# A change to a kernel

A Trainium2 kernel in Tile for eight cores. Each change is traced through the code before it is run; then its result is given, and at the end why.

## The inputs

From the reference program:

~~~python
kernel_name = 'mk_adaln_d1_jaxref_r4_faec64'
~~~

The reference program's inputs, by name, type and shape, before any split over the cores:

~~~text
L0_attn_x: bfloat16 [4, 1024, 1024]
L0_attn_wq_w: bfloat16 [1024, 1024]
L0_attn_wq_b: bfloat16 [1024]
L0_attn_wk_w: bfloat16 [1024, 256]
L0_attn_wk_b: bfloat16 [256]
L0_attn_wv_w: bfloat16 [1024, 256]
L0_attn_wv_b: bfloat16 [256]
L0_attn_wo_w: bfloat16 [1024, 1024]
L0_attn_wo_b: bfloat16 [1024]
L0_ffn_router_w: bfloat16 [4, 1024]
L0_ffn_A: bfloat16 [4, 16, 1024]
L0_ffn_B: bfloat16 [4, 1024, 16]
L0_c: bfloat16 [4, 1024]
L0_wmod: bfloat16 [1024, 6144]
~~~

## The kernel

This version passes the check below. Parts that the changes do not touch are left out, as marked.

~~~python
import contextlib
import math
import numpy as np
import concourse.bass as bass
import concourse.tile as tile
from concourse import mybir
from concourse.libnrt import PhysicalAddress, get_dma_mask_from_physical, logical_to_physical_core_id
F32 = mybir.dt.float32
F16 = mybir.dt.float16
BF16 = mybir.dt.bfloat16
ALU = mybir.AluOpType
AF = mybir.ActivationFunctionType
AX = mybir.AxisListType
PSUM = bass.MemoryType.PSUM
# ... lines 15 to 17 left out
UNITS = 4
# ... lines 19 to 30 left out
LIGHT = 0.5
LARGE, SMALL, NONE = range(3)
class Jobs:
    def __init__(self):
        self.queue, self.now, self.held, self.closed = [], 0, None, False
    def add(self, name, gen, *behind, kind=LARGE):
        self.queue.append([name, gen, 0, kind, behind])
# ... lines 38 to 74 left out
    def finish(self, name):
        while any(j[0] == name for j in self.queue):
            self.advance(self.held or next(j for j in self.queue if j[0] == name))
    def drain(self):
        while self.queue:
            self.now += 1
            for job in list(self.queue):
                if job in self.queue and self.may_run(job):
                    self.advance(job)
                    while self.held:
                        self.advance(job)
def kernel(tc, ins, outs):
# ... lines 87 to 89 left out
    bq, bk, bv, bo = (ins["L0_attn_w%s_b" % k] for k in "qkvo")
    router, A, B = ins["L0_ffn_router_w"], ins["L0_ffn_A"], ins["L0_ffn_B"]
    out = outs[0][:, :, :].rearrange("b s d -> (b s) d")
    groups = [list(range(8))]
    pool_only = [mybir.EngineType.Pool]
    pid = nc.partition_id()
    batch = pid // 2
    def after(inst, *earlier):
        for e in earlier:
            tc.add_manual_dep(inst.ins, e.ins.name, SYNC_DEP, reason="keeps the DMA queues free for the exchange")
    with (
        tc.sbuf_pool(name="cst", bufs=1) as cst,
        tc.sbuf_pool(name="wrk", bufs=3) as wrk,
        tc.sbuf_pool(name="ppool", bufs=12) as ppool,
        tc.tile_pool(name="psO", bufs=1, space=PSUM) as psO,
        tc.tile_pool(name="psM", bufs=1, space=PSUM) as psM,
        tc.tile_pool(name="dram", bufs=1, space=bass.MemoryType.DRAM) as dram,
        contextlib.ExitStack() as stack,
    ):
        early_cm = tc.tile_pool(name="psE", bufs=6, space=PSUM)
        psE = early_cm.__enter__()
        nc.scalar.preload_act_table_set("natural_log_exp_and_others")
        csb = cst.tile([32, 128], BF16, name="csb")
        nc.sync.dma_start(csb[:], cin[:, :].rearrange("b (c p) -> (b c) p", p=128))
        ident_d = nc.inline_tensor(np.eye(128, dtype=np.float32))
        identf = cst.tile([128, 128], F32, name="identf")
# ... lines 116 to 138 stand in the diff
        mallB = cst.tile([128, 8, 16], F32, name="mallB")
        KT = [cst.tile([128, 2, 512], F16, name="KT%d" % k) for k in range(2)]
        V = [[cst.tile([128, 4, 4, 33], F16, name="V%d%d" % (k, i)) for i in range(2)] for k in range(2)]
        land = dram.tile([3, 8, 128, 1024], BF16, name="land")
# ... lines 143 to 154 stand in the diff
        sil = cst.tile([32, 128], F32, name="sil")
        nc.vector.tensor_scalar(sil[:], csb[:], -80.0, -1.0, ALU.max, ALU.mult)
        nc.scalar.activation(sil[:], sil[:], AF.Exp)
        nc.scalar.activation(sil[:], sil[:], AF.Ln, bias=1.0)
        nc.scalar.activation(sil[:], sil[:], AF.Exp, scale=-1.0)
        ident = cst.tile([128, 128], F16, name="ident")
        nc.vector.tensor_copy(ident[:], identf[:])
        identb = cst.tile([128, 128], BF16, name="identb")
        nc.vector.tensor_copy(identb[:], identf[:])
        silh = cst.tile([32, 128], F16, name="silh")
        nc.vector.tensor_mul(silh[:], sil[:], csb[:])
        tp = psM.tile([128, 32], F16, tag="m", name="tp")
        nc.tensor.transpose(tp[:], silh[:], ident[0:32, 0:32])
        silT = cst.tile([128, 4, 8], F16, name="silT")
        modA = cst.tile([128, 16], F32, name="modA")
        modB = cst.tile([128, 32], F32, name="modB")
        def modulation(wm, nb, mall, sem, mod):
            mps = psM.tile([128, nb, 4], F32, tag="m", name="mps")
# ... lines 173 to 178 left out
            yield
            mloc = cst.tile([128, nb * 4], F32, name="mloc%d" % nb)
            evacs["mod%d" % nb] = nc.vector.tensor_copy(mloc[:], mps[:].rearrange("p j b -> p (j b)"))
            inc = cc.remote_dma_broadcast_einops(mall[:], mloc[:], remote_sem=sem, repeat="R p f -> S p R f")
            cc.wait_inc(sem, inc, acquire=[mall[:]])
            yield
            nc.vector.tensor_copy(
                mod[:], mall[:].rearrange("p r (j b) -> p (r j) b", b=4)[:, :, bass.ds(batch, 1)].rearrange("p n b -> p (n b)")
            )
            yield
        evacs = {}
        sa, ca = modA[:, 0:8], modA[:, 8:16]
        ga, sb, cb, gb = (modB[:, 8 * v : 8 * v + 8] for v in range(4))
        first_mod = modulation(wmA, 2, mallA, s_mod[0], modA)
        hT = [cst.tile([128, 512], F16, name="hT%d" % c) for c in range(8)]
        xh = cst.tile([128, 4, 1024], F16, name="xh", tag="xh_osb")
        tps = [psE.tile([128, 2, 512], F16, tag="e", name="tps%d" % k) for k in range(4)]
        warm = psO.tile([128, 512], F32, tag="o", name="warm")
        stats = [cst.tile([128, 12], F32, name="st%d" % t) for t in range(4)]
        mvs = [cst.tile([128, 4], F32, name="mv%d" % t) for t in range(4)]
        def ln_stats(t):
            nc.vector.bn_stats(stats[t][:, 0:6], xs[:, t, 0:512])
            nc.vector.bn_stats(stats[t][:, 6:12], xs[:, t, 512:1024])
            nc.vector.bn_aggr(mvs[t][:, 0:2], stats[t][:])
            nc.scalar.activation(mvs[t][:, 2:3], mvs[t][:, 1:2], AF.Ln, bias=epsv[:])
            nc.scalar.activation(mvs[t][:, 2:3], mvs[t][:, 2:3], AF.Exp, scale=-0.5)
        def ln_apply(t, on_act):
            mean, rstd, nmr = mvs[t][:, 0:1], mvs[t][:, 2:3], mvs[t][:, 3:4]
            if on_act:
                nc.vector.scalar_tensor_tensor(nmr, mean, -1.0, rstd, ALU.mult, ALU.mult)
                nc.scalar.activation(xh[:, t], xs[:, t], AF.Identity, bias=nmr, scale=rstd)
            else:
                nc.vector.tensor_scalar(xh[:, t], xs[:, t], mean, rstd, ALU.subtract, ALU.mult)
        def turn(t):
            for c in range(8):
                nc.tensor.transpose(tps[c // 2][:, c % 2, t * 128 : (t + 1) * 128], xh[:, t, c * 128 : (c + 1) * 128], ident[:])
# ... lines 215 to 222 stand in the diff
        ln_stats(1)
        ln_apply(0, True)
        next(first_mod)
        next(first_mod)
        ln_apply(1, True)
        turn(0)
        ln_stats(2)
        turn(1)
# ... lines 231 to 237 stand in the diff
        nc.vector.tensor_scalar_add(ca, ca, 1.0)
        ln_apply(3, False)
        turn(3)
        for c in (0, 2, 1, 3, 4, 6, 5, 7):
            src = tps[c // 2][:, c % 2]
            if c // 2 % 2 == 0:
                nc.vector.tensor_scalar(hT[c][:], src, ca[:, c : c + 1], sa[:, c : c + 1], ALU.mult, ALU.add)
            else:
# ... lines 246 to 252 stand in the diff
            nc.gpsimd.memset(V[0][i][:, :, :, 32:33], 1.0)
        QT = cst.tile([128, 8, 512], F16, name="QT")
        wqg = wqs[:].rearrange("p c (i j f d) -> p c i f j d", i=2, j=4, f=4)
        def send_pair(dst, src, sem):
            for arm in tc.SwitchCoreId(pool_only):
                to, n = _peer(arm, (arm.logical % 8) ^ 1)
                assert n == ENGINES_SAME
                cc.remote_dma(dst, src, remote_sem=sem, **to)
            cc.wait_inc(sem, ENGINES_SAME, acquire=[dst])
        def k_proj(i, pool, tag, split=(2, 5)):
            ps = pool.tile([128, 512], F32, tag=tag, name="kps")
            for n, c in enumerate((0, 2, 1, 3, 4, 6, 5, 7)):
                nc.tensor.matmul(ps[:], wks[:, c, i * 128 : (i + 1) * 128], hT[c][:], start=(n == 0), stop=(n == 7))
                if n in split:
                    yield 3.0, 0, True, LARGE
            if i == 0:
                for h in range(2):
                    nc.scalar.activation(KT[0][:, 0, 256 * h : 256 * h + 256], ps[:, 256 * h : 256 * h + 256], AF.Identity, bias=bcol[:, 8:9])
            else:
                nc.vector.tensor_scalar_add(KT[0][:, 1], ps[:], bcol[:, 9:10])
            send_pair(KT[1][:, i], KT[0][:, i], s_k[i])
            yield 2.0, 0, False, NONE
        ordered = {}
        def q_order(g):
            wqp = wrk.tile([128, 8, 128], BF16, name="wqp", tag="wqp", bufs=2)
            nc.vector.tensor_copy(wqp[:].rearrange("p c (j d) -> p c j d", d=32), wqg[:, :, g // 4, g % 4])
            return wqp
        def q_proj(g, pool, tag, split=(2, 5)):
            wqp = ordered.pop(g) if g in ordered else q_order(g)
            ps = pool.tile([128, 512], F32, tag=tag, name="qps")
            for c in range(8):
                nc.tensor.matmul(ps[:], wqp[:, c], hT[c][:], start=(c == 0), stop=(c == 7))
                if c in split:
                    yield 3.0, 0, True, LARGE
            halves = (0, 256, 512) if g == 0 else (0, 512)
            for lo, hi in zip(halves, halves[1:]):
                nc.vector.tensor_scalar_add(QT[:, g, lo:hi], ps[:, lo:hi], bcol[:, g : g + 1])
            yield 2.0, 0, False, NONE
            if g < 7:
                ordered[g + 1] = q_order(g + 1)
            yield 0.0, 0, False, NONE
        def v_proj(i, pool, tag):
            ps = pool.tile([128, 4, 4, 32], F32, tag=tag, name="vps")
            for t in range(4):
                for c in range(8):
                    nc.tensor.matmul(
                        ps[:, t].rearrange("p j d -> p (j d)"), hT[c][:, t * 128 : (t + 1) * 128], wvs[:, c, i * 128 : (i + 1) * 128],
                        start=(c == 0), stop=(c == 7),
                    )
                if t in ((1, 2) if i else (1,)):
                    yield 3.0, 0, True, LARGE
            evacs["v%d" % i] = nc.vector.tensor_add(
                V[0][i][:, :, :, 0:32], ps[:],
                bvb[:, i * 128 : (i + 1) * 128].rearrange("p (j d) -> p j d", d=32).unsqueeze(1).to_broadcast([128, 4, 4, 32]),
            )
            send_pair(V[1][i][:], V[0][i][:], s_v[i])
            yield 2.0, 0, False, NONE
        ordered[0] = q_order(0)
        for gen in (k_proj(0, psE, "e"), q_proj(0, psE, "e")):
            for _ in gen:
                pass
        early_cm.__exit__(None, None, None)
        psS = stack.enter_context(tc.tile_pool(name="psS", bufs=3, space=PSUM, reuse_waits="tile"))
# ... lines 316 to 330 stand in the diff
            after(nc.sync.dma_start(arows[0:64, :], A[:, :, :].rearrange("e r d -> (e r) d")), evacs["mod4"])
            after(nc.sync.dma_start(arows[64:68, :], router[:, :]), evacs["mod4"])
            for e in range(4):
                after(nc.sync.dma_start(bsb[:, :, e], B[e].rearrange("(c p) r -> p c r", p=128)), evacs["mod4"])
        wog = wos[:].bitcast(F16)
        gabc = cst.tile([128, 1024], F16, name="gabc")
        gw = cst.tile([128, 1024], F32, name="gw")
        ART = cst.tile([128, 8, 68], F16, name="ART")
        ARM = cst.tile([128, 8, 68], F16, name="ARM")
        abias = cst.tile([128, 68], F32, name="abias")
        bg = cst.tile([128, 8, 64], F16, name="bg")
        BG = cst.tile([64, 1024], F16, name="BG")
# ... lines 343 to 348 stand in the diff
            next(mod)
            yield 1.0, 0, False, NONE
            late_loads()
# ... lines 352 to 363 stand in the diff
        def gates():
            for hf in range(2):
                ps = psM.tile([128, 512], F32, tag="m", name="gps")
                for k in range(4):
                    c = hf * 4 + k
# ... lines 369 to 375 stand in the diff
        def ffn_weights():
            for hf in range(2):
                ps = psM.tile([128, 4, 68], BF16, tag="m", name="aps")
                for k in range(4):
                    c = hf * 4 + k
                    nc.tensor.transpose(ps[:, k], arows[:, c * 128 : (c + 1) * 128], identb[0:68, 0:68])
                nc.vector.tensor_copy(ART[:, hf * 4 : hf * 4 + 4], ps[:])
                for k in range(4):
# ... lines 384 to 389 stand in the diff
            nc.vector.tensor_copy(abias[:], ps[:])
            yield 1.0, 1, False, NONE
            for c in range(8):
                nc.vector.tensor_scalar(bg[:, c], bsb[:, c].rearrange("p e r -> p (e r)"), gb[:, c : c + 1], 4.0, ALU.mult, ALU.mult)
            yield 1.0, 1, False, LARGE
            ps = psM.tile([64, 8, 128], F16, tag="m", name="bgps")
            for c in range(8):
# ... lines 397 to 402 stand in the diff
        def bank(shape, dtype, name):
            pool, tag = (psS, "s") if late else (psM, "m")
            return pool.tile(shape, dtype, tag=tag, name=name)
        denoms = cst.tile([128, 4, 8, 4], F32, name="denoms")
        ones = cst.tile([128, 1], F32, name="ones")
        nc.gpsimd.memset(ones[:], 1.0)
        count = cst.tile([128, 1], F32, name="count")
        low = cst.tile([128, 128], F32, name="low")
        def share_count():
            r = denoms[:].rearrange("p t g j -> p (t g j)")
            nc.vector.tensor_scalar(low[:], r, SAFE[0], None, ALU.is_ge)
            nc.vector.scalar_tensor_tensor(low[:], r, SAFE[1], low[:], ALU.is_le, ALU.mult, accum_out=count[:])
            inc = cc.remote_dma_broadcast_einops(counts[:], count[:], remote_sem=s_count, repeat="R p f -> S p R f")
            cc.wait_inc(s_count, inc, acquire=[counts[:]])
        def out_of_range(engines):
            ps = bank([1, 8], F32, "cps")
            nc.tensor.matmul(ps[:], ones[:], counts[:].rearrange("p r f -> p (r f)"), start=True, stop=True)
# ... lines 420 to 422 left out
            nc.vector.tensor_scalar(bad[:], total[:], -1.0, 8.0 * 128 * 128, ALU.mult, ALU.add)
            return nc.values_load(
                bad[0:1, 0:1], engines=engines, min_val=0, max_val=8 * 128 * 128,
                skip_runtime_bounds_check_because="it counts some of that many reciprocals",
            )
        def exact(t, g):
            i = g // 4
            for j in range(4):
                rows = slice(32 * j, 32 * j + 32)
                m = wrk.tile([128, 4], F32, name="m", tag="m4", bufs=1)
                pe = wrk.tile([128, 8, 128], BF16, name="pe", tag="pe", bufs=1)
                pT = wrk.tile([128, 8, 128], BF16, name="pT", tag="pT", bufs=1)
                s2 = [bank([128, 512], F32, "s2") for _ in range(2)]
                for k in range(2):
                    nc.tensor.matmul(s2[k][:], QT[rows, g, t * 128 : (t + 1) * 128], KT[k][rows, i, :], start=True, stop=True)
                    nc.vector.reduce_max(m[:, k : k + 1], s2[k][:], axis=AX.X)
                nc.vector.tensor_max(m[:, 2:3], m[:, 0:1], m[:, 1:2])
                nc.vector.tensor_scalar_mul(m[:, 3:4], m[:, 2:3], -scale)
                for k in range(2):
                    nc.scalar.activation(pe[:, 4 * k : 4 * k + 4].rearrange("p a b -> p (a b)"), s2[k][:], AF.Exp, bias=m[:, 3:4], scale=scale)
# ... lines 443 to 457 left out
        def scores(units):
# ... lines 459 to 470 left out
            for h in range(2):
                pt = ppool.tile([128, 2, 512], BF16, tag="p", name="pt")
                nc.scalar.activation(pt[:], sp[h][:], AF.Exp, bias=EXP_SHIFT, scale=scale)
                for u in range(2):
                    ptiles[units[2 * h + u]] = pt[:, u]
        def pv(unit):
            ch, g, kg, j = unit
            kts, tiles = blocks(unit)
            n, t0 = len(tiles), tiles[0]
            whole = 8 * n
            left = pv_left.setdefault((ch, g), whole)
            if left == whole:
                otile[0] = psO.tile([128, n, 4, 33], F32, tag="o", name="ot")
            ot, pt = otile[0], ptiles.pop(unit)
            for k, kt in enumerate(kts):
                for t in range(n):
                    nc.tensor.matmul(
                        ot[:, t, j, :], pt[:, (k * n + t) * 128 : (k * n + t + 1) * 128], V[kt // 4][g // 4][:, kt % 4, j, :],
                        start=(left == whole and k == 0 and t == 0),
                        stop=(left == 1 and k == len(kts) - 1 and t == n - 1),
                    )
            pv_left[ch, g] = left - 1
            if left > 1:
                return False
            den = denoms[:, t0 : t0 + n, g, :].unsqueeze(3)
            nc.vector.tensor_scalar_max(den, ot[:, :, :, 32:33], 1e-37)
            rl = wrk.tile([128, n, 4, 1], F32, name="rl", tag="rl")
            nc.vector.reciprocal(rl[:], den)
            nc.vector.tensor_mul(
                osb[:, t0 : t0 + n, g * 128 : (g + 1) * 128].rearrange("p t (j d) -> p t j d", d=32),
                ot[:, :, :, 0:32], rl[:].to_broadcast([128, n, 4, 32]),
            )
            if (ch, g) in ((2, 3), (2, 5)):
                jobs.add("turn%d" % g, turn_last(range(4) if g == 3 else range(4, 6)), "gates")
            for t in tiles:
                for k, (lo, hi) in enumerate(PARTS[t]):
                    if hi == g + 1:
                        jobs.add("part%d%d" % (t, k), project(t, lo, hi), "gates", "part%d%d" % (t, k - 1))
                        if hi == 8:
                            jobs.add("tail%d" % t, tail(t), "ffn", "part%d%d" % (t, k), kind=NONE)
# ... lines 511 to 517 stand in the diff
            n = hi - lo
            if lo == 0 and t in x1s:
                nc.vector.tensor_add(x1s[t][:], xs[:, t], gw[:])
            elif lo == 0:
                start_residual(t)
            x1 = x1s[t]
            ps = bank([128, n, 128], F16, "otp")
            oT = wrk.tile([128, 4, 128], F16, name="oT", tag="oT")
            for c in range(n):
                nc.tensor.transpose(ps[:, c], osb[:, t, (lo + c) * 128 : (lo + c + 1) * 128], ident[:])
            if late:
                nc.scalar.copy(oT[:, 0:n], ps[:])
            else:
                nc.vector.tensor_copy(oT[:, 0:n], ps[:])
            yield n / 4, 1, False, LARGE
            for nh in range(2):
                cols = slice(nh * 512, (nh + 1) * 512)
                ps = bank([128, 512], F32, "wops")
                for c in range(n):
                    nc.tensor.matmul(ps[:], oT[:, c], wog[:, lo + c, cols], start=(c == 0), stop=(c == n - 1))
                    if c == 1 and n > 2:
                        yield 1.5, 0, True, LARGE
                nc.vector.tensor_add(x1[:, cols], ps[:], x1[:, cols])
                if hi == 8:
                    if not late:
                        yield 2.0, 0, False, NONE
                    nc.vector.bn_stats(sts[t][:, nh], x1[:, cols])
                yield 2.0, 0, False, LARGE
        oT3 = cst.tile([128, 8, 128], F16, name="oT3")
        turned = set()
        def turn_last(gs):
            ps = bank([128, len(gs), 128], F16, "otp")
# ... lines 550 to 571 stand in the diff
            rstd = wrk.tile([128, 1], F32, name="rstd2", tag="rstd2")
# ... lines 573 to 594 stand in the diff
                nc.tensor.matmul(ps[:], hT2[:, c], ARM[:, c], start=(c == 0), stop=(c == 7))
            ml = wrk.tile([128, 72], F32, name="ml", tag="ml")
            nc.vector.memset(ml[:, 68:72], -3.0e38)
# ... lines 598 to 603 stand in the diff
            yield 0.0, 1, False, NONE
            ex = wrk.tile([128, 4], F32, name="ex", tag="ex")
            nc.scalar.activation(ex[:], ml[:, 64:68], AF.Exp, bias=nm[:])
            yield 0.0, 1, False, NONE
            gt = wrk.tile([128, 4, 1], F32, name="gt", tag="gt")
            gs = wrk.tile([128, 1], F32, name="gs", tag="gs")
            nc.vector.scalar_tensor_tensor(
                gt[:].rearrange("p e o -> p (e o)"), ml[:, 64:68], top[:, 1:2], ex[:], ALU.is_ge, ALU.mult, accum_out=gs[:]
            )
            nc.vector.reciprocal(gs[:], gs[:])
            mg = wrk.tile([128, 4, 16], F16, name="mg", tag="mg")
            nc.vector.scalar_tensor_tensor(
                mg[:], ml[:, 0:64].rearrange("p (e r) -> p e r", r=16), gs[:], gt[:].to_broadcast([128, 4, 16]), ALU.mult, ALU.mult
            )
            yield 0.0, 1, False, SMALL
            ps = bank([64, 128], F16, "mgps")
# ... lines 620 to 636 stand in the diff
            sem = s_y[t + (nh or 0)]
            whole = land[t] if nh is None else last[:, nh]
            for arm in tc.SwitchCoreId(pool_only):
                rank = arm.logical % 8
                if rank == 0:
                    cc.wait_inc(sem, 3 * ENGINES_SAME + 4 * ENGINES_CROSS, acquire=[whole])
                else:
                    to, n = _peer(arm, 0)
                    assert n == (ENGINES_SAME if rank < 4 else ENGINES_CROSS)
                    dst = land[t, rank] if nh is None else last[:, nh, rank]
                    cc.remote_dma(dst, ysb[:, t, cols], remote_sem=sem, **to)
            with tc.If(pid == 0):
                nc.sync.dma_start(ov[t, :, 0, cols], ysb[:, t, cols])
                if nh is None:
                    nc.sync.dma_start(ov[t, :, 1:8], land[t, 1:8].rearrange("r p d -> p r d"))
                else:
                    nc.sync.dma_start(ov[t, :, 1:4, cols], last[:, nh, 1:4])
                    nc.scalar.dma_start(ov[t, :, 4:8, cols], last[:, nh, 4:8])
        def send_again():
            for arm in tc.SwitchCoreId(pool_only):
                rank = arm.logical % 8
                if rank == 0:
                    cc.wait_inc(s_again, 4 * (3 * ENGINES_SAME + 4 * ENGINES_CROSS), acquire=[again[:]])
                else:
                    to, n = _peer(arm, 0)
                    for t in range(4):
                        cc.remote_dma(again[t, rank], ysb[:, t], remote_sem=s_again, **to)
            with tc.If(pid == 0):
                for t in range(4):
                    nc.scalar.dma_start(ov[t, :, 0], ysb[:, t])
                    nc.scalar.dma_start(ov[t, :, 1:8], again[t, 1:8].rearrange("r p d -> p r d"))
        jobs = Jobs()
        jobs.add("q1", q_proj(1, psM, "m", (3,)))
        jobs.add("v0", v_proj(0, psO, "o"))
        jobs.add("middle", middle_loads(), "v0", kind=NONE)
        for g in (2, 3):
            jobs.add("q%d" % g, q_proj(g, psM, "m"))
        jobs.add("k1", k_proj(1, psM, "m"))
        jobs.add("v1", v_proj(1, psM, "m"))
        jobs.add("mod", second_modulation(), "v1")
        jobs.add("q4", q_proj(4, psM, "m"), "v1")
        jobs.add("gates", gates(), "mod")
        jobs.add("q5", q_proj(5, psM, "m"), "q4")
# ... lines 680 to 689 stand in the diff
                if g >= 4:
                    jobs.finish("k1")
            scores(step)
            values_first, group_end = jobs.closed and not group_end, False
            if not values_first:
                jobs.first_slot(4.0 if n < 4 else 3.0)
            if n >= 4:
                jobs.finish("v0")
                for _ in range(8 if jobs.spent <= 1 and not values_first else 5):
                    if not units or units[0] not in done:
                        break
                    if units[0][1] == 4:
                        jobs.finish("v1")
                    if group_end := pv(units.pop(0)):
                        break
# ... lines 705 to 726 stand in the diff
                    exact(t, g)
                for gen in (project(t, 0, 4), project(t, 4, 8), tail(t, redo=True)):
                    for _ in gen:
                        pass
            send_again()
~~~

## The check

Each version is built for the chip and then run in the instruction-level simulator with its race detector on. The run must end, and the outputs must be finite and agree with the reference within bounds. A version can fail by a data race, a semaphore race, a deadlock, NaN or inf, wrong values, a read of memory that it has not written, or a refusal by the build. The simulator fills memory that was never written with NaN and refuses most reads of bytes that still belong to an earlier tile. Tile gives a tile its slot at its first write; tiles of one tag take their slots in the order in which the code first writes them, while other ready work may be reordered; a deadlock over slots is found when the kernel is built.

## Change 1, to the kernel above

~~~diff
--- before.py
+++ after.py
@@ -116,23 +116,24 @@
         nc.scalar.dma_start(identf[:], ident_d[:])
         xs = cst.tile([128, 4, 1024], BF16, name="xs")
         xrows = x[0].rearrange("(t p) d -> p t d", p=128)
-        wmA = cst.tile([128, 8, 256], BF16, name="wmA")
-        wmB = cst.tile([128, 8, 512], BF16, name="wmB")
+        wmA = cst.tile([128, 8, 256], BF16, name="wmA", tag="wmA")
+        wmB = cst.tile([128, 8, 512], BF16, name="wmB", tag="wmB")
         wmv = wmod[:, :].rearrange("(c p) n -> p c n", p=128)
         for t in range(2):
             nc.sync.dma_start(xs[:, t], xrows[:, t])
         nc.sync.dma_start(wmA[:], wmv[:, :, bass.ds(pid * 256, 256)])
         for t in range(2, 4):
             nc.sync.dma_start(xs[:, t], xrows[:, t])
-        wks = cst.tile([128, 8, 256], BF16, name="wks")
+        wks = cst.tile([128, 8, 256], BF16, name="wks", tag="wks")
         nc.sync.dma_start(wks[:], wk[:, :].rearrange("(c p) n -> p c n", p=128))
-        brow = cst.tile([10, 128], BF16, name="brow")
+        brow = cst.tile([18, 128], BF16, name="brow")
         for i in range(2):
             nc.gpsimd.dma_start(
                 brow[4 * i : 4 * i + 4, :].rearrange("g (j d) -> g j d", j=4),
                 bq[512 * i : 512 * i + 512].rearrange("(j f d) -> f j d", j=4, f=4),
             )
         nc.gpsimd.dma_start(brow[8:10, :], bk[:].rearrange("(g p) -> g p", p=128))
+        nc.gpsimd.dma_start(brow[10:18, :], bo[:].rearrange("(g p) -> g p", p=128))
         bvb = cst.tile([128, 256], BF16, name="bvb")
         nc.gpsimd.dma_start(bvb[:], bv[:].unsqueeze(0).to_broadcast([128, 256]))
         mallA = cst.tile([128, 8, 8], F32, name="mallA")
@@ -143,12 +144,13 @@
         again = dram.tile([4, 8, 128, 1024], BF16, name="again")
         counts = cst.tile([128, 8, 1], F32, name="counts")
         last = cst.tile([128, 2, 8, 512], BF16, name="last")
+        W2all = cst.tile([128, 8, 4, 68], F16, name="W2all")
         cc = stack.enter_context(tc.collective(
-            replica_groups=groups, sems=13,
-            shared_outs=[mallA[:], mallB[:], KT[1][:], V[1][0][:], V[1][1][:], land[:], last[:], again[:], counts[:]],
+            replica_groups=groups, sems=14,
+            shared_outs=[mallA[:], mallB[:], KT[1][:], V[1][0][:], V[1][1][:], land[:], last[:], again[:], counts[:], W2all[:]],
         ))
         s_mod, s_k, s_v, s_y = cc.sems[0:2], cc.sems[2:4], cc.sems[4:6], cc.sems[6:11]
-        s_count, s_again = cc.sems[11:13]
+        s_count, s_again, s_w2 = cc.sems[11:14]
         stack.enter_context(tc.manual_schedule(engines=set(IN_ORDER)))
         epsv = cst.tile([128, 1], F32, name="epsv")
         nc.vector.memset(epsv[:], 1e-5)
@@ -215,8 +217,8 @@
         def warm_up(t, n):
             for k in range(n):
                 nc.tensor.matmul(warm[:], identb[:], xs[:, t, 0:512], start=True, stop=True)
-        bps = psM.tile([128, 10], BF16, tag="m", name="bps")
-        bcol = cst.tile([128, 10], F32, name="bcol")
+        bps = psM.tile([128, 18], BF16, tag="m", name="bps")
+        bcol = cst.tile([128, 18], F32, name="bcol")
         ln_stats(0)
         nc.vector.tensor_copy(silT[:].rearrange("p b c -> p (b c)"), tp[:])
         warm_up(0, 5)
@@ -231,7 +233,7 @@
         ln_stats(3)
         ln_apply(2, False)
         warm_up(1, 1)
-        nc.tensor.transpose(bps[:], brow[:], identb[0:10, 0:10])
+        nc.tensor.transpose(bps[:], brow[:], identb[0:18, 0:18])
         nc.vector.tensor_copy(bcol[:], bps[:])
         turn(2)
         next(first_mod)
@@ -246,7 +248,7 @@
                 nc.scalar.activation(hT[c][:], src, AF.Identity, bias=sa[:, c : c + 1], scale=ca[:, c : c + 1])
         wqs = cst.tile([128, 8, 1024], BF16, name="wqs")
         wqv = wq[:, :].rearrange("(c p) n -> p c n", p=128)
-        wvs = cst.tile([128, 8, 256], BF16, name="wvs")
+        wvs = cst.tile([128, 8, 256], BF16, name="wvs", tag="wvs")
         after(nc.sync.dma_start(wqs[:, :, 0:512], wqv[:, :, 0:512]), evacs["mod2"])
         after(nc.sync.dma_start(wvs[:], wv[:, :].rearrange("(c p) n -> p c n", p=128)), evacs["mod2"])
         for i in range(2):
@@ -316,15 +318,18 @@
         wos = cst.tile([128, 8, 1024], BF16, name="wos")
         arows = cst.tile([68, 1024], BF16, name="arows")
         bsb = cst.tile([128, 8, 4, 16], BF16, name="bsb")
-        bob = cst.tile([128, 1024], BF16, name="bob")
         def middle_loads():
             after(nc.sync.dma_start(wqs[:, :, 512:1024], wqv[:, :, 512:1024]), evacs["v0"])
             after(nc.sync.dma_start(wmB[:], wmv[:, :, bass.ds(2048 + pid * 512, 512)]), evacs["v0"])
             yield 0.0, 0, False, NONE
         def late_loads():
+            bob = shared["bob"] = cst.tile([128, 1024], BF16, name="bob", tag="wvs")
+            wown = shared["wown"] = cst.tile([128, 1024], BF16, name="wown", tag="wks")
             first = nc.sync.dma_start(bob[:], bo[:].unsqueeze(0).to_broadcast([128, 1024]))
             after(first, evacs["mod4"])
             wov = wo[:, :].rearrange("(cc j f d) n -> j d cc f n", cc=2, j=4, f=4)
+            for j in range(4):
+                after(nc.sync.dma_start(wown[32 * j : 32 * j + 32, :], wov[j, :, bass.ds(pid // 4, 1), bass.ds(pid % 4, 1)].rearrange("d a b n -> d (a b n)")), evacs["mod4"])
             for j in range(4):
                 for i in range(2):
                     after(nc.sync.dma_start(wos[32 * j : 32 * j + 32, 4 * i : 4 * i + 4], wov[j, :, i]), evacs["mod4"])
@@ -343,6 +348,16 @@
         gah = cst.tile([128, 8], F16, name="gah")
         sbh = cst.tile([128, 8], F16, name="sbh")
         sgn = cst.tile([128, 8], F32, name="sgn")
+        gall = cst.tile([128, 8, 4], F32, name="gall")
+        sgall = cst.tile([128, 8, 4], F32, name="sgall")
+        W2 = cst.tile([128, 8, 68], F16, name="W2")
+        w2own = cst.tile([128, 4, 68], F16, name="w2own")
+        gwc = cst.tile([128, 8], F16, name="gwc")
+        gwh = cst.tile([128, 1024], F16, name="gwh")
+        one = cst.tile([128, 1], F16, name="one")
+        nc.gpsimd.memset(one[:], 1.0)
+        base = cst.tile([128, 2, 68], F32, name="base")
+        shared = {}
         def second_modulation():
             mod = modulation(wmB, 4, mallB, s_mod[1], modB)
             next(mod)
@@ -352,12 +367,17 @@
             yield 0.0, 4, False, NONE
             next(mod)
             nc.gpsimd.tensor_scalar_add(cb, cb, 1.0)
-            for g_ in (ga, gb):
-                nc.gpsimd.tensor_scalar(sgn[:], g_, 0.0, 2.0, ALU.is_ge, ALU.mult)
-                nc.gpsimd.tensor_scalar_add(sgn[:], sgn[:], -1.0)
-                nc.gpsimd.tensor_mul(g_, g_, sgn[:])
+            every = mallB[:].rearrange("p r (j b) -> p (r j) b", b=4)
+            nc.gpsimd.tensor_copy(gall[:], every[:, 0:8])
+            for g_, sg in ((ga, sgn[:]), (gb, sgn[:]), (gall[:], sgall[:])):
+                nc.gpsimd.tensor_scalar(sg, g_, 0.0, 2.0, ALU.is_ge, ALU.mult)
+                nc.gpsimd.tensor_scalar_add(sg, sg, -1.0)
+                nc.gpsimd.tensor_mul(g_, g_, sg)
                 nc.gpsimd.tensor_scalar_max(g_, g_, 0.25)
-                nc.gpsimd.tensor_mul(g_, g_, sgn[:])
+                nc.gpsimd.tensor_mul(g_, g_, sg)
+            nc.gpsimd.tensor_mul(gwc[:], ga, bcol[:, 10:18])
+            nc.gpsimd.tensor_scalar_add(sgall[:], every[:, 16:24], 1.0)
+            nc.gpsimd.tensor_mul(gall[:], gall[:], sgall[:])
             nc.gpsimd.tensor_copy(gah[:], ga)
             nc.gpsimd.tensor_copy(sbh[:], sb)
             yield 0.0, 1, False, NONE
@@ -369,7 +389,8 @@
                     nc.tensor.matmul(ps[:, k * 128 : (k + 1) * 128], gah[:, c : c + 1].to_broadcast([128, 128]), ident[:], start=True, stop=True)
                 nc.vector.tensor_copy(gabc[:, hf * 512 : (hf + 1) * 512], ps[:])
                 yield 1.0, 1, False, NONE if hf else LARGE
-            nc.gpsimd.tensor_mul(gw[:], bob[:], gabc[:])
+            nc.gpsimd.tensor_mul(gw[:], shared["bob"][:], gabc[:])
+            nc.gpsimd.tensor_copy(gwh[:], gw[:])
             for c in range(8):
                 nc.vector.tensor_mul(wog[:, c], wos[:, c], gabc[:])
                 yield 0.0, 1, False, NONE
@@ -384,6 +405,10 @@
                     c = hf * 4 + k
                     nc.vector.tensor_scalar_mul(ARM[:, c], ART[:, c], cb[:, c : c + 1])
                 yield 1.0, 1, False, LARGE
+            ARG = shared["ARG"] = cst.tile([128, 8, 4, 68], F16, name="ARG", tag="wmB")
+            nc.gpsimd.tensor_mul(
+                ARG[:], ART[:].unsqueeze(2).to_broadcast([128, 8, 4, 68]), gall[:].unsqueeze(3).to_broadcast([128, 8, 4, 68])
+            )
             ps = psM.tile([128, 68], F32, tag="m", name="abps")
             for c in range(8):
                 nc.tensor.matmul(ps[:], sbh[:, c : c + 1].to_broadcast([128, 128]), ART[:, c], start=(c == 0), stop=(c == 7))
@@ -397,6 +422,38 @@
                 nc.tensor.transpose(ps[:, c], bg[:, c], ident[:])
             nc.vector.tensor_copy(BG[:], ps[:].rearrange("p c q -> p (c q)"))
             yield 2.0, 1, False, NONE
+        def output_to_router():
+            ARG, woT = shared["ARG"], cst.tile([128, 8, 128], BF16, name="woT", tag="wmA")
+            ps = psM.tile([128, 8, 128], BF16, tag="m", name="wtp")
+            for c in range(8):
+                nc.tensor.transpose(ps[:, c], shared["wown"][:, c * 128 : (c + 1) * 128], identb[:])
+            nc.vector.tensor_copy(woT[:], ps[:])
+            yield 2.0, 1, False, LARGE
+            ps = psM.tile([128, 272], F32, tag="m", name="w2ps")
+            for c in range(8):
+                nc.tensor.matmul(ps[:], woT[:, c], ARG[:, c].rearrange("p b n -> p (b n)"), start=(c == 0), stop=(c == 7))
+            nc.vector.tensor_copy(w2own[:].rearrange("p b n -> p (b n)"), ps[:])
+            w2all = W2all[:].rearrange("p r b n -> p r (b n)")
+            inc = cc.remote_dma_broadcast_einops(w2all, w2own[:].rearrange("p b n -> p (b n)"), remote_sem=s_w2, repeat="R p f -> S p R f")
+            cc.wait_inc(s_w2, inc, acquire=[w2all])
+            yield 2.0, 5, False, NONE
+            nc.vector.tensor_copy(W2[:], W2all[:, :, bass.ds(batch, 1)].rearrange("p r a n -> p r (a n)"))
+            yield 0.0, 0, False, NONE
+        def residual_to_router():
+            xT3 = cst.tile([128, 8, 128], BF16, name="xT3", tag="wmA")
+            ps = psM.tile([128, 8, 128], BF16, tag="m", name="xtp")
+            for c in range(8):
+                nc.tensor.transpose(ps[:, c], xs[:, 3, c * 128 : (c + 1) * 128], identb[:])
+            nc.vector.tensor_copy(xT3[:], ps[:])
+            yield 2.0, 1, False, SMALL
+            ps = psM.tile([128, 2, 68], F32, tag="m", name="bsps")
+            for c in range(8):
+                nc.tensor.matmul(ps[:, 0], xT3[:, c], ARM[:, c], start=(c == 0), stop=False)
+                nc.tensor.matmul(ps[:, 0], gwc[:, c : c + 1].to_broadcast([128, 128]), ARM[:, c], start=False, stop=(c == 7))
+            for c in range(8):
+                nc.tensor.matmul(ps[:, 1], one[:].to_broadcast([128, 128]), ARM[:, c], start=(c == 0), stop=(c == 7))
+            nc.vector.tensor_copy(base[:], ps[:])
+            yield 2.0, 0, False, NONE
         scale = 1.0 / math.sqrt(32.0)
         osb = cst.tile([128, 4, 1024], F16, name="osb", tag="xh_osb")
         late, x1s, sts = {}, {}, {}
@@ -511,7 +568,7 @@
             return True
         ysb = cst.tile([128, 4, 1024], BF16, name="ysb")
         def start_residual(t):
-            x1s[t] = wrk.tile([128, 1024], F32, name="x1", tag="x1", bufs=4)
+            x1s[t] = wrk.tile([128, 1024], F32, name="x1", tag="x1", bufs=3)
             sts[t] = wrk.tile([128, 2, 6], F32, name="st2", tag="st2", bufs=4)
             nc.gpsimd.tensor_add(x1s[t][:], xs[:, t], gw[:])
         def project(t, lo, hi):
@@ -550,22 +607,24 @@
             for k, g in enumerate(gs):
                 nc.tensor.transpose(ps[:, k], osb[:, 3, g * 128 : (g + 1) * 128], ident[:])
             dst = oT3[:, gs[0] : gs[-1] + 1]
-            if gs[-1] == 7:
-                nc.scalar.copy(dst, ps[:])
-            else:
-                nc.vector.tensor_copy(dst, ps[:])
+            nc.vector.tensor_copy(dst, ps[:])
             turned.update(gs)
             yield 1.0, 0, False, NONE
-            if 0 in gs:
-                start_residual(3)
-        def project_last(acc, g):
-            if g not in turned:
-                for _ in turn_last(range(g, g + 1)):
-                    pass
-            for nh in range(2):
-                nc.tensor.matmul(acc[:, nh], oT3[:, g], wog[:, g, nh * 512 : (nh + 1) * 512], start=(g == 0), stop=(g == 7))
+        def add_last(nh, gs):
+            cols = slice(nh * 512, (nh + 1) * 512)
+            for g in gs:
+                if g < 0:
+                    nc.tensor.matmul(acc[nh], identb[:], xs[:, 3, cols], start=True, stop=False)
+                    nc.tensor.matmul(acc[nh], ident[:], gwh[:, cols], start=False, stop=False)
+                else:
+                    nc.tensor.matmul(acc[nh], oT3[:, g], wog[:, g, cols], start=False, stop=(g == 7))
+        def mid_last(raw, gs):
+            for g in gs:
+                if g < 0:
+                    nc.tensor.matmul(raw, identf[:], base[:, 0], start=True, stop=False)
+                else:
+                    nc.tensor.matmul(raw, oT3[:, g], W2[:, g], start=False, stop=(g == 7))
         def tail(t, redo=False):
-            final = t == 3 and not redo
             x1 = x1s[t]
             mv = wrk.tile([128, 2], F32, name="mv2", tag="mv2")
             nc.vector.bn_aggr(mv[:], sts[t][:].rearrange("p a b -> p (a b)"))
@@ -573,22 +632,16 @@
             nc.scalar.activation(rstd[:], mv[:, 1:2], AF.Ln, bias=epsv[:])
             nc.scalar.activation(rstd[:], rstd[:], AF.Exp, scale=-0.5)
             yield 0.0, 1, False, NONE
-            xh2 = wrk.tile([128, 1024], F16, name="xh2", tag="xh2")
+            xh2 = wrk.tile([128, 1024], F16, name="xh2", tag="xh2", bufs=2)
             for nh in range(2):
                 cols = slice(nh * 512, (nh + 1) * 512)
                 (nc.gpsimd if t < 2 and not redo else nc.vector).tensor_scalar(xh2[:, cols], x1[:, cols], mv[:, 0:1], rstd[:], ALU.subtract, ALU.mult)
-            if final:
-                share_count()
             yield 0.0, 2 if t < 2 else 1, False, SMALL
             ps = bank([128, 8, 128], F16, "htp")
-            hT2 = wrk.tile([128, 8, 128], F16, name="hT2", tag="hT2")
+            hT2 = wrk.tile([128, 8, 128], F16, name="hT2", tag="hT2", bufs=2)
             for c in range(8):
                 nc.tensor.transpose(ps[:, c], xh2[:, c * 128 : (c + 1) * 128], ident[:])
-            if final:
-                nc.scalar.copy(hT2[:, 0:4], ps[:, 0:4])
-                nc.vector.tensor_copy(hT2[:, 4:8], ps[:, 4:8])
-            else:
-                nc.vector.tensor_copy(hT2[:], ps[:])
+            nc.vector.tensor_copy(hT2[:], ps[:])
             yield 2.0, 1, False, SMALL
             ps = bank([128, 68], F32, "mips")
             for c in range(8):
@@ -598,6 +651,19 @@
             nc.vector.tensor_add(ml[:, 0:68], ps[:], abias[:])
             top = wrk.tile([128, 8], F32, name="top", tag="top")
             yield LIGHT, 0, False, NONE
+            yield from route(ml, top)
+            mgT = turned_mg.pop()
+            yield LIGHT, 0, False, SMALL
+            for nh in range(2):
+                cols = slice(nh * 512, (nh + 1) * 512)
+                ps = bank([128, 512], F32, "dps")
+                nc.tensor.matmul(ps[:], mgT[:], BG[:, cols], start=True, stop=True)
+                nc.vector.tensor_add(ysb[:, t, cols], ps[:], x1[:, cols])
+                yield 1.0, 1, False, NONE if nh else SMALL
+            if not redo:
+                send(t, None)
+        turned_mg = []
+        def route(ml, top):
             nc.vector.max(top[:], ml[:, 64:72])
             nm = wrk.tile([128, 1], F32, name="nm", tag="nm")
             nc.vector.tensor_scalar_mul(nm[:], top[:, 0:1], -1.0)
@@ -620,17 +686,37 @@
             nc.tensor.transpose(ps[:], mg[:].rearrange("p e r -> p (e r)"), ident[:])
             mgT = wrk.tile([64, 128], F16, name="mgT", tag="mgT")
             nc.vector.tensor_copy(mgT[:], ps[:])
-            yield LIGHT, 0, False, SMALL
+            turned_mg.append(mgT)
+        def tail_last(raw):
+            x1 = wrk.tile([128, 2, 512], F32, name="x1l", tag="x1", bufs=3)
+            y = psS.tile([128, 2, 512], F32, tag="s", name="y")
             for nh in range(2):
-                cols = slice(nh * 512, (nh + 1) * 512)
-                ps = bank([128, 512], F32, "dps")
-                nc.tensor.matmul(ps[:], mgT[:], BG[:, cols], start=True, stop=True)
-                nc.vector.tensor_add(ysb[:, t, cols], ps[:], x1[:, cols])
-                if final:
-                    send(t, nh)
-                yield 1.0, 1, False, NONE if nh else SMALL
-            if not final and not redo:
-                send(t, None)
+                nc.scalar.copy(x1[:, nh], acc[nh])
+                nc.tensor.matmul(y[:, nh], identf[:], x1[:, nh], start=True, stop=False)
+            st = cst.tile([128, 2, 6], F32, name="stl")
+            mv = cst.tile([128, 4], F32, name="mvl")
+            for nh in range(2):
+                nc.vector.bn_stats(st[:, nh], acc[nh])
+            nc.vector.bn_aggr(mv[:, 0:2], st[:].rearrange("p a b -> p (a b)"))
+            nc.scalar.activation(mv[:, 2:3], mv[:, 1:2], AF.Ln, bias=epsv[:])
+            nc.scalar.activation(mv[:, 2:3], mv[:, 2:3], AF.Exp, scale=-0.5)
+            ml = cst.tile([128, 72], F32, name="ml3")
+            top = cst.tile([128, 8], F32, name="top3")
+            corr = cst.tile([128, 68], F32, name="corr3")
+            nc.vector.memset(ml[:, 68:72], -3.0e38)
+            share_count()
+            nc.vector.scalar_tensor_tensor(mv[:, 3:4], mv[:, 0:1], -1.0, mv[:, 2:3], ALU.mult, ALU.mult)
+            nc.vector.scalar_tensor_tensor(corr[:], base[:, 1], mv[:, 3:4], abias[:], ALU.mult, ALU.add)
+            nc.vector.scalar_tensor_tensor(ml[:, 0:68], raw, mv[:, 2:3], corr[:], ALU.mult, ALU.add)
+            for _ in route(ml, top):
+                pass
+            mgT = turned_mg.pop()
+            for nh in range(2):
+                nc.tensor.matmul(y[:, nh], mgT[:], BG[:, nh * 512 : (nh + 1) * 512], start=False, stop=True)
+            nc.scalar.copy(ysb[:, 3, 0:512], y[:, 0])
+            nc.vector.tensor_copy(ysb[:, 3, 512:1024], y[:, 1])
+            for nh in range(2):
+                send(3, nh)
         ov = out.rearrange("(r t p) d -> t p r d", t=4, p=128)
         def send(t, nh):
             cols = slice(0, 1024) if nh is None else slice(nh * 512, (nh + 1) * 512)
@@ -680,10 +766,12 @@
         jobs.add("ffn", ffn_weights(), "mod")
         for g in (6, 7):
             jobs.add("q%d" % g, q_proj(g, psM, "m"), "q%d" % (g - 1))
+        jobs.add("w2", output_to_router(), "ffn")
+        jobs.add("base", residual_to_router(), "w2", kind=SMALL)
         runs = [(0, range(4)), (1, range(2)), (0, range(4, 8)), (1, range(2, 8)), (2, range(8))]
         units = [(ch, g, kg, j) for ch, gs in runs for g in gs for kg in range(2 * len(CHUNKS[ch])) for j in range(4)]
         steps = [units[k : k + UNITS] for k in range(0, len(units), UNITS)]
-        done, group_end = [], False
+        done, group_end, acc, todo = [], False, {}, [range(-1, 2), range(2, 6)]
         for n, step in enumerate(steps):
             for ch, g, kg, j in step:
                 jobs.finish("q%d" % g)
@@ -705,22 +793,41 @@
             if values_first:
                 jobs.first_slot(4.0 if n < 4 else 3.0)
             jobs.second_slot()
+            if n > len(steps) - 4 and not jobs.queue and todo:
+                if not acc:
+                    acc0 = psM.tile([128, 512], F32, tag="m", name="acc0")
+                    acc[0] = acc0[:]
+                add_last(0, todo.pop(0))
             if n:
                 done += steps[n - 1]
-        for name in ("turn3", "turn5"):
-            jobs.finish(name)
+        jobs.drain()
         late["on"] = True
-        acc = psS.tile([128, 2, 512], F32, tag="s", name="acc")
-        for g in range(8):
-            while units and units[0][1] <= g:
-                pv(units.pop(0))
-            project_last(acc, g)
-        for nh in range(2):
-            cols = slice(nh * 512, (nh + 1) * 512)
-            nc.vector.tensor_add(x1s[3][:, cols], acc[:, nh], x1s[3][:, cols])
-            nc.vector.bn_stats(sts[3][:, nh], x1s[3][:, cols])
-        jobs.add("tail3", tail(3), "ffn", kind=NONE)
-        jobs.drain()
+        if not acc:
+            acc0 = psM.tile([128, 512], F32, tag="m", name="acc0")
+            acc[0] = acc0[:]
+        fin = psS.tile([128, 2, 512], F32, tag="s", name="fin")
+        acc[1], raw = fin[:, 0], fin[:, 1, 0:68]
+        while len(units) > UNITS:
+            pv(units.pop(0))
+        for _ in turn_last(range(6, 7)):
+            pass
+        for gs in todo:
+            add_last(0, gs)
+        add_last(1, range(-1, 2))
+        while units:
+            pv(units.pop(0))
+        add_last(1, range(2, 6))
+        mid_last(raw, range(-1, 6))
+        add_last(0, range(6, 7))
+        add_last(1, range(6, 7))
+        mid_last(raw, range(6, 7))
+        for _ in turn_last(range(7, 8)):
+            pass
+        add_last(0, range(7, 8))
+        add_last(1, range(7, 8))
+        mid_last(raw, range(7, 8))
+        tail_last(raw)
+        x1s[3], sts[3] = x1s[0], sts[0]
         with tc.If(out_of_range(mybir.ALL_ENGINES), preferred_fallthrough_block=False):
             for t in range(4):
                 for g in range(8):
~~~

### Trace

1. The diff, hunk by hunk.
 - Tags wmA, wmB, wks and wvs are named. brow grows from 10 to 18 rows and takes bo.
 - W2all is added as a shared output; sems go from 13 to 14, adding s_w2.
 - bps and bcol go to 18 columns, and the transpose uses identb[0:18, 0:18].
 - bob moves to tag "wvs" and wown is added on "wks", both loaded in late_loads.
 - gall, sgall, W2, w2own, gwc, gwh, one and base are added.
 - second_modulation also clamps gall; gates writes gwh; ffn_weights writes ARG on tag "wmB".
 - Jobs output_to_router and residual_to_router are added, with woT and xT3 on tag "wmA".
 - Tag "x1" goes from bufs=4 to bufs=3; xh2 and hT2 get bufs=2.
 - project_last becomes add_last and mid_last. tail is split into tail and route, and tail_last is added with x1l (tag "x1") and y (psS).
 - The end of the kernel is rewritten around acc0 (psM) and fin (psS), and `x1s[3], sts[3] = x1s[0], sts[0]` is set before the redo block.

2. Biases. brow rows 0:8 come from bq, 8:10 from bk and 10:18 from bo, so all 18 are written before the transpose. `bcol[:, 10:18]` has chunk c in column c, matching ga's layout. K uses columns 8 and 9 as before.

3. Semaphores. `cc.sems[11:14]` has three names for 14 sems. s_w2 gets one broadcast and one `cc.wait_inc(s_w2, inc, acquire=[w2all])`, the form s_mod uses. W2 is copied only from W2all after that acquire. Nothing else increments s_w2.

4. Reused weight slots. wks is 8*256*2 = 4096 B per partition and wown is 2048 B. wvs is 4096 B and bob 2048 B. wmB is 8192 B and ARG is 8*4*68*2 = 4352 B. wmA is 4096 B; woT and xT3 are 2048 B each. All fit.
 Is an old tile read after its successor's first write? wvs is last read in v1, and "mod" is behind "v1". wmB is read in modulation, which finishes before "ffn" starts. woT's matmuls precede xT3, because "base" is behind "w2". k1 is queued before v1, but no listed dependency places it before late_loads. Jobs' selection lines are left out, so that order is not claimed.

5. Router algebra. mallB viewed as (r j) b has 32 columns: 0:8 is ga, 16:24 is cb. gall becomes clamped ga times (1 + cb) per batch. wown takes cc = pid//4 and f = pid%4, so rank r holds group g = r, which is what `W2[:, g]` expects. base[:, 0] is (x + gw) through ARM and base[:, 1] is the column sum of ARM. In tail_last, raw*rstd + (base1*(-mean*rstd) + abias) is the normalised router product. The values agree.

6. PSUM zero regions. In residual_to_router, group ps[:, 0] closes before ps[:, 1] starts in the same bank. The Trainium skill's PSUM page says a first matmul clears only the bits of its 2 KiB bank, so the finished sums stay. fin[:, 0] and fin[:, 1] are 2048 B each, hence separate banks, and acc0 is in psM; three open groups sit in three banks. y's halves also have one bank each. Banks: psO 1 + psM 1 + psS 3*2 = 8.

7. The "s" tag at the end. First writes run in this order: otp for g = 6, fin, otp for g = 7, y, then mgps. fin and y are live together while one slot turns over for the rest. Three slots are enough.

8. Can acc0 block psM? It is opened only with `not jobs.queue` and n > len(steps) - 4. If (2,5) finished in a later trip, turn5 would ask for the single "m" slot while acc0 holds it. At n = len-3, `done` reaches steps[len-5]. If chunk 2 has two steps per g, that is the end of g = 5, so a caught-up stream adds turn5 just before the test. CHUNKS and the slot methods are left out, so this cannot be decided.

9. The "x1" tag. Main-path projection calls `start_residual(t)` on the first part of a tile. For t = 3 the call in turn_last is removed, and t = 3 is handled by add_last. That leaves x1s[0], x1s[1] and x1s[2]: three tiles in three slots. The fourth is tail_last's `wrk.tile([128, 2, 512], F32, name="x1l", tag="x1", bufs=3)`, first written by `nc.scalar.copy(x1[:, nh], acc[nh])`. It needs one of the three to be released.

10. When are those three released? tail(t) reads them last on the main path, and jobs.drain() ends the tails before tail_last. Is that their last access? After tail_last the code sets `x1s[3], sts[3] = x1s[0], sts[0]`, and the If block runs `project(t, 0, 4), project(t, 4, 8), tail(t, redo=True)` over range(4). There `if lo == 0 and t in x1s` holds, so `nc.vector.tensor_add(x1s[t][:], xs[:, t], gw[:])` writes the same tile objects for t = 0, 1 and 2. No new tile is made. A tile's release depends on all its accessors, so none of the three is free before the If block.

11. Could the If block be ordered before x1l? No. Its condition out_of_range is called after tail_last, and under manual_schedule the If block keeps its place on the Activation engine, behind the x1l copies. The block is scheduled as one unit. It also uses ysb and psS slots behind the tail. So x1l waits on a release that stands behind x1l. Before the change four slots served four tiles, and the redo reused those same tiles, so no such wait existed. Whether the branch is taken at run time does not matter, since the accessors are in the built code.

12. Other pools. sts keeps bufs=4 with three tiles. xh2 and hT2 are fresh tiles at each call, so the redo block holds none of the earlier ones. stl, mvl, ml3, top3 and corr3 are in cst with names of their own.

13. Ranking. Step 8 and k1's place in step 4 rest on unseen lines. The x1 cycle is visible: four tiles, three slots, and three earlier tiles still to be accessed in the redo block. The forecast is a slot deadlock found at build, at x1l's first write.

Verdict before the run: it deadlocks (chance of passing: 13 in 100).

### Result

The version deadlocked.

~~~text
concourse.bass_interp.DeadlockException: Deadlock detected!
Tile x1l_6980 (needed by I-6982, InstTensorCopy from kernel.py::694) is waiting for a slot of tag 'x1' of pool 'wrk' (bufs=3); all of that tag's slots are held by x1_3842, x1_3991, x1_4410.
If the tiles on a line above must be live at the same time, raise bufs= for their tag or give some of them another tag.
Core 0, ins I-6983, InstMatmult from kernel.py::695 deadlocked waiting for instruction I-6982, InstTensorCopy from kernel.py::694 to complete in instruction I-6983
Core 0, ins I-6984, InstTensorCopy from kernel.py::694 deadlocked waiting for instruction I-6982, InstTensorCopy from kernel.py::694 to start in instruction I-6984
Core 0, ins I-6985, InstMatmult from kernel.py::695 deadlocked waiting for instruction I-6984, InstTensorCopy from kernel.py::694 to complete in instruction I-6985
Core 0, ins I-6985, InstMatmult from kernel.py::695 deadlocked waiting for instruction I-6983, InstMatmult from kernel.py::695 to start in instruction I-6985
Core 0, ins I-6988, InstBNStats from kernel.py::699 deadlocked waiting for instruction I-6982, InstTensorCopy from kernel.py::694 to complete in instruction I-6988
Core 0, ins I-6989, InstBNStats from kernel.py::699 deadlocked waiting for instruction I-6984, InstTensorCopy from kernel.py::694 to complete in instruction I-6989
Core 0, ins I-6989, InstBNStats from kernel.py::699 deadlocked waiting for instruction I-6988, InstBNStats from kernel.py::699 to start in instruction I-6989
Core 0, ins I-6990, InstBNStatsAggregate from kernel.py::700 deadlocked waiting for instruction I-6988, InstBNStats from kernel.py::699 to complete in instruction I-6990
Core 0, ins I-6990, InstBNStatsAggregate from kernel.py::700 deadlocked waiting for instruction I-6989, InstBNStats from kernel.py::699 to complete in instruction I-6990
Core 0, ins I-6991, InstActivation from kernel.py::701 deadlocked waiting 
~~~

## Trying a fix

Steps 9 to 11 found it: x1l_6980 waits at I-6982 for tag 'x1' (bufs=3), held by x1_3842, x1_3991 and x1_4410. A repair must give x1l a slot free before the redo; "wmA" holds exactly its 4096 B, and xT3 ends there before tail_last.

~~~diff
--- before.py
+++ after.py
@@ -689,5 +689,5 @@
             turned_mg.append(mgT)
         def tail_last(raw):
-            x1 = wrk.tile([128, 2, 512], F32, name="x1l", tag="x1", bufs=3)
+            x1 = cst.tile([128, 2, 512], F32, name="x1l", tag="wmA")
             y = psS.tile([128, 2, 512], F32, tag="s", name="y")
             for nh in range(2):
~~~

The last users of "wmA" are wmA, woT and xT3, and the "base" job has ended once jobs.drain() returns, so x1l waits only for finished matmuls. The redo block touches none of them, and three x1 tiles fit three slots. No SBUF is added. The remaining risk is a race or wrong value in the new router path that the deadlock hid; the visible order and algebra make that less likely than a pass. Chance of passing: 82 in 100.

The patched version passed the check.

The run confirms that moving x1l to "wmA" ends the slot deadlock and that no second fault stood behind it for this check; the patched version was not run on a chip. The patch cures the fault. It keeps every part of the change and gives up no overlap that the printed lines show: the xT3 matmuls that release the slot stand before the last matmuls into `acc` in the Tensor engine's order.

## Why change 1 failed

The rule comes from how Tile counts a tile's accessors: a slot of a tag is free only after every traced access to its tile, and accesses in a block under `tc.If` are traced whether or not the block runs. Before the change `bufs=4` held four tiles, the redo reused those same tiles, and no later tile asked for the tag.

On a chip. The build stops while the instructions are being ordered, so no program exists and nothing reaches a chip.

The trace in hindsight. The forecast was right, by the right cause. Steps 9 to 11 decided it.

Step 8 is wrong in one word: `acc0` is not opened only under the loop's test, because `if not acc:` after `jobs.drain()` can open it too. By then `late` sends `bank` to psS, so that opening blocks nothing.

Step 8 and k1's place in step 4 rested on left-out lines and were left open. The patched version differs by one line, outside both places, so it carries the same `acc0` opening and the same wks and wvs reuse. Its pass settles both for the check: neither deadlocks the build.

To carry over. When a change lowers a tag's `bufs` or adds a new tile on it, list every later access to the older tiles, including those in a conditional fallback reached through a dictionary such as `x1s`. A tile that the fallback still uses holds its slot until after that block, even if the branch is never taken.
